# A change to a kernel

A Trainium2 kernel in raw Bass for eight cores. Each change is traced through the code before it is run; then its result is given, and at the end why.

## The inputs

From the reference program:

~~~python
kernel_name = 'mk_dlrm_tower_d1_rec_r8_9563c3'
~~~

The reference program's inputs, by name, type and shape, before any split over the cores:

~~~text
dense_ctx: float32 [2048, 16]
ids: int32 [2048, 39]
tbl_0: float32 [125000, 16]
tbl_1: float32 [125000, 16]
tbl_2: float32 [1250, 16]
tbl_3: float32 [12500, 16]
tbl_4: float32 [12500, 16]
tbl_5: float32 [12500, 16]
tbl_6: float32 [1000, 16]
tbl_7: float32 [125000, 16]
tbl_8: float32 [12500, 16]
tbl_9: float32 [125000, 16]
tbl_10: float32 [1250, 16]
tbl_11: float32 [1250, 16]
tbl_12: float32 [125000, 16]
tbl_13: float32 [1250, 16]
tbl_14: float32 [12500, 16]
tbl_15: float32 [125000, 16]
tbl_16: float32 [1000, 16]
tbl_17: float32 [125000, 16]
tbl_18: float32 [1250, 16]
tbl_19: float32 [125000, 16]
tbl_20: float32 [125000, 16]
tbl_21: float32 [1000, 16]
tbl_22: float32 [1250, 16]
tbl_23: float32 [12500, 16]
tbl_24: float32 [12500, 16]
tbl_25: float32 [1250, 16]
tbl_26: float32 [12500, 16]
tbl_27: float32 [1250, 16]
tbl_28: float32 [1250, 16]
tbl_29: float32 [1000, 16]
tbl_30: float32 [1250, 16]
tbl_31: float32 [125000, 16]
tbl_32: float32 [1250, 16]
tbl_33: float32 [12500, 16]
tbl_34: float32 [1250, 16]
tbl_35: float32 [1000, 16]
tbl_36: float32 [1250, 16]
tbl_37: float32 [1250, 16]
tbl_38: float32 [125000, 16]
W_top1: float32 [272, 512]
b_top1: float32 [512]
W_top2: float32 [512, 256]
b_top2: float32 [256]
W_top3: float32 [256, 1]
L0_rec_w0: float32 [39, 39, 128]
L0_rec_w1: float32 [39, 64, 128]
L0_rec_w2: float32 [39, 64, 128]
L0_rec_b0: float32 [128]
L0_rec_b1: float32 [128]
L0_rec_b2: float32 [128]
~~~

## The kernel

This version passes the check below. Parts that the changes do not touch are left out, as marked.

~~~python
from collections import namedtuple
from contextlib import ExitStack
import concourse.bass as bass
from concourse import mybir
F32 = mybir.dt.float32
F32R = mybir.dt.float32r
I32 = mybir.dt.int32
ALU = mybir.AluOpType
ACT = mybir.ActivationFunctionType
AX_X = mybir.AxisListType.X
CORES = 8
P = 128
FIELDS = 39
D = 16
S = 128
HALF = S // 2
ROWS = 256
CHUNKS = 16
CHUNK_ROWS = [ROWS // CHUNKS] * CHUNKS
ROW0 = [sum(CHUNK_ROWS[:c]) for c in range(CHUNKS)]
RW = CHUNK_ROWS[0]
W = RW * D
JT = 3
T0 = 7
ROWS0 = JT * FIELDS
LAST0 = (JT - 1) * FIELDS
PARTS0 = [range(0, 4), range(4, T0)]
XROWS = 64
TK = 20
GT = 5
PARTS = TK // GT
SPLIT = [3, 2, 3, 2]
MAX_SPLIT = max(SPLIT)
SPLITS = sum(SPLIT)
WHOLES = TK - SPLITS
SPLIT_TILES = [(layer, (part + 1) * GT - SPLIT[part] + at) for layer in (1, 2) for part in range(PARTS) for at in range(SPLIT[part])]
WHOLE_TILES = [(layer, part * GT + at) for layer in (1, 2) for part in range(PARTS) for at in range(GT - SPLIT[part])]
PRODS = 5
HIGHS = 5
LOWS = 5
AHEAD = 3
FILLS = PARTS * GT // 2
SLOTS = AHEAD * PARTS
LAG = 2
STEP = P // RW
LOOKUPS = -(-FIELDS // STEP)
N_LOOKUPS = CHUNKS * LOOKUPS
LOOKUP0 = [c * LOOKUPS for c in range(CHUNKS)]
AGAIN = -(-(JT * T0 - 1) // STEP)
GATHER_FIRST = 15
UNDER_WAY = [LOOKUPS, 2, 2]
GATHER_EACH = 16
WARM = 24
BRIDGE = 20
Group = namedtuple("Group", "layer chunk part")
def lookups(c):
    return [(f0, min(STEP, FIELDS - f0)) for f0 in range(0, FIELDS, STEP)]
SEL0 = STEP * LOOKUPS
SEL_W = HALF + FIELDS + SEL0
PICK_W = FIELDS + (JT - 1) * T0 + T0 - 1
PAIRED = HALF + FIELDS
SEL_PARTS = 7
def sequence():
    order = [Group(0, 0, part) for part in range(len(PARTS0))]
    for c in range(CHUNKS):
        order += [Group(1, c, part) for part in range(PARTS)]
        after = [Group(0, c + 1, part) for part in range(len(PARTS0))] if c + 1 < CHUNKS else []
        if c in (1, 2):
            order += [Group(2, c - 1, part) for part in range(2)] + after + [Group(2, c - 1, part) for part in range(2, PARTS)]
        else:
            order += after + [Group(2, c - 1, part) for part in range(PARTS if c else 0)]
    return order + [Group(2, CHUNKS - 1, part) for part in range(PARTS)]
GROUPS = sequence()
INDEX = {g: n for n, g in enumerate(GROUPS)}
def first_of(layer, c):
    return INDEX[Group(layer, c, 0)]
def last_of(layer, c):
    return INDEX[Group(layer, c, (len(PARTS0) if layer == 0 else PARTS) - 1)]
SUBS = [n for n, g in enumerate(GROUPS) if g.layer]
SUB_OF = {n: s for s, n in enumerate(SUBS)}
def is_stacked(part):
    return part == PARTS - 1
def subs_until(n):
    return sum(m <= n for m in SUBS)
def tiles_in(g):
    return len(PARTS0[g.part]) if g.layer == 0 else GT
def split_at(layer, part):
    return (layer - 1) * SPLITS + sum(SPLIT[:part])
def whole_at(layer, part):
    return (layer - 1) * WHOLES + sum(GT - many for many in SPLIT[:part])
def build(nc, dense_t_in, ids, table, w0_fwd, w0_swp, w12, small, wt1, wt2, out):
# ... lines 92 to 95 left out
    with ctx:
        def sb(name, shape, dt=F32):
            return ctx.enter_context(nc.sbuf_tensor(name, shape, dt))
        def bank(name):
            return ctx.enter_context(nc.psum_tensor(name, [P, 512], F32))
        def sem(name):
            return ctx.enter_context(nc.semaphore(name))
        x0_rows = nc.dram_tensor("x0_rows", (CHUNKS * XROWS * W,), F32, kind="Internal")
        w0_sb = sb("w0_sb", [P, T0, S])
        w_whole = sb("w_whole", [P, 2 * WHOLES, S])
        w_high = sb("w_high", [P, 2 * SPLITS, S], F32R)
        w_low = sb("w_low", [P, 2 * SPLITS, S], F32R)
# ... lines 108 to 111 left out
        x0_three = sb("x0_three", [P, 2, W])
        xh = sb("xh", [P, SLOTS, GT, W])
        prod = sb("prod", [P, PRODS, GT, W])
        high = sb("high", [P, HIGHS, MAX_SPLIT + 1, W], F32R)
        low = sb("low", [P, LOWS, MAX_SPLIT, W], F32R)
# ... lines 117 to 126 left out
        wt2_sb = top[2][:, 0:M1 * H2].rearrange("p (k m) -> p k m", m=H2)
        ident = sb("ident", [P, P])
        sel_sb = sb("sel_sb", [P, SEL_W + PICK_W + RW])
        x0_two = sb("x0_two", [PAIRED, W], F32R)
        h1 = pair0[:, 0, 0:M1, :]
        h2 = pair0[:, 0, M1:M1 + M2, :]
        y_sb = pair0[0:1, 1, 0, :]
# ... lines 134 to 136 left out
        bt2_sb = small_sb[:, 3 + M1:3 + M1 + M2]
        wt3_sb = small_sb[:, 3 + M1 + M2:3 + M1 + 2 * M2].unsqueeze(2)
        PIECES = 2
        stage = [xh[:, 2 * PARTS + i].rearrange("p t w -> p (t w)")[:, 0:SPLITS * S]
                 .rearrange("p (t s) -> p t s", s=S) for i in range(PIECES)]
        placed = xh[:, PARTS]
        picks = low[0:PAIRED].rearrange("p s t w -> p (s t w)")
        pick_xh, pick_pair = picks[:, 0:TK * P], picks[:, TK * P:TK * P + (T0 + 1) * ROWS0]
        w0_swapped = prod[:, PRODS - 1].rearrange("p t w -> p (t w)")[:, 0:T0 * S].rearrange("p (t s) -> p t s", s=S)
        z0, z1, x0_ps, xk1 = bank("z0"), bank("z1"), bank("x0_ps"), bank("xk1")
        late = ctx.enter_context(nc.psum_tensor("z2_xk2", [P, 4 * 512], F32))
        z2 = [late[:, i * 512:(i + 1) * 512] for i in range(2)]
        xk2 = [late[:, i * 512:(i + 1) * 512] for i in range(2, 4)]
        fill_ps = [b[:, 0:2 * W] for b in (x0_ps, z1, xk1, z2[0], z2[1], xk2[0], xk2[1])]
        FILL_BANK = [0, 1, 2, 3, 4, 5, 6, 0, 3, 4]
        FIRST_FILLS = 3
        first_pairs = late[0:ROWS0, 0:T0 * W].rearrange("p (t w) -> p t w", w=W)
        h1_ps = [b[:, 0:ROWS] for b in (z0, z1, xk1, x0_ps)]
        h2_ps = [b[:, 0:ROWS] for b in xk2]
        y_ps = z0[0:1, ROWS:2 * ROWS]
# ... lines 157 to 167 left out
        s_placed = sem("lookups_placed")
        s_x0col = sem("x0_columns")
        s_x0high = sem("x0_high_ready")
        s_x0low = sem("x0_low_ready")
        s_spread = sem("first_pairs_spread")
        s_three0 = sem("first_x0_three_ready")
        s_fillps = sem("xh_spread")
        s_fill = sem("xh_filled")
        s_small = sem("small_loaded")
        s_w0zero = sem("w0_zeroed")
        s_w0sum = sem("w0_summed")
        s_whigh = sem("w_high_ready")
        s_wlow = sem("w_low_ready")
# ... lines 181 to 186 left out
        s_x0ps = sem("x0_ps_ready")
# ... lines 188 to 193 left out
        s_lowsum = sem("lows_summed")
        s_z = [sem(f"z{layer}_read") for layer in range(3)]
# ... lines 196 to 206 left out
        def x0_at(c, field):
            return (c * XROWS + field) * W
        def xh_slot(c, part):
            return (c * PARTS + part) % SLOTS
        def halves(part):
            many = GT - is_stacked(part)
            pieces = [(0, 0, 2 * part * GT, GT), (HALF, 0, (2 * part + 1) * GT, many)]
            return pieces + [(HALF, many, 2 * part * GT + many, 1)] * (many < GT)
        def xh_loads(c, part):
            return 16 * len(halves(part)) * (c // AHEAD + (c % AHEAD > 0))
        def loads_of(c):
            return (c + 1) // 2
        def z_of(layer, c):
            return (z0, z1, z2[c % 2])[layer][:, 0:W]
        def prod_tiles(n):
            g = GROUPS[n]
            return prod[0:ROWS0 if g.layer == 0 else P, n % PRODS, 0:tiles_in(g), :]
        def prod_sub(s):
            return prod[:, SUBS[s] % PRODS, GT - SPLIT[GROUPS[SUBS[s]].part]:GT, :]
        def high_sub(s):
            part = GROUPS[SUBS[s]].part
            first = MAX_SPLIT + 1 - SPLIT[part] if is_stacked(part) else 0
            return high[:, s % HIGHS, first:first + SPLIT[part], :]
        def low_sub(s):
            return low[:, s % LOWS, 0:SPLIT[GROUPS[SUBS[s]].part], :]
        def piece(i):
            return slice(i * SPLITS, (i + 1) * SPLITS)
        @block.sync
        def _(sp):
            for i, some in enumerate((slice(0, LOOKUPS), slice(LOOKUPS, N_LOOKUPS))):
                sp.dma_start(ids_sb[:, :, some], ids[:, :, some]).then_inc(s_ids[i], 16)
            sp.dma_start(w0_sb[0:ROWS0], w0_fwd).then_inc(s_w0, 16)
            sp.dma_start(w0_swapped[0:ROWS0], w0_swp).then_inc(s_w0, 16)
            def load_stage(i, part):
                first, last = i * SPLITS, (i + 1) * SPLITS - 1
                if part == 0:
                    sp.dma_start(stage[i][:, 0:GT], w12[:, first:first + GT, :]).then_inc(s_stage[i][0], 16)
                    return
                sp.dma_start(stage[i][:, GT:SPLITS - 1], w12[:, first + GT:last, :]).then_inc(s_stage[i][1], 16)
                for lo in (0, HALF):
                    sp.dma_start(stage[i][lo:lo + HALF, SPLITS - 1:SPLITS], w12[0:HALF, last:last + 1, :]
                                 ).then_inc(s_stage[i][1], 16)
            def load_whole(i, part):
                at = slice(i * WHOLES + part * GT, i * WHOLES + (part + 1) * GT)
                sp.dma_start(w_whole[:, at, :], w12[:, 2 * SPLITS + at.start:2 * SPLITS + at.stop, :]
                             ).then_inc(s_whole[i][part], 16)
# ... lines 253 to 267 left out
            load_whole(1, 1)
            def store_x0(c):
                for n in range(LOOKUP0[c], LOOKUP0[c] + LOOKUPS):
                    if n < GATHER_FIRST:
                        sp.wait_ge(s_first[n], 16)
                if LOOKUP0[c] + LOOKUPS > GATHER_FIRST:
                    sp.wait_ge(s_gather[c], 16 * (LOOKUP0[c] + LOOKUPS - max(LOOKUP0[c], GATHER_FIRST)))
                full, used = LOOKUPS - 1, RW * lookups(c)[-1][1]
                for field, n0, n1, rows in ((0, 0, full, P), (0, full, LOOKUPS, used), (FIELDS, 0, AGAIN, P)):
                    sp.dma_start(bass.AP(x0_rows, x0_at(c, field) + n0 * P * D, [[D, rows], [P * D, n1 - n0], [1, D]]),
                                 emb[0:rows, LOOKUP0[c] + n0:LOOKUP0[c] + n1, :]).then_inc(s_x0[c % 2], 16)
            def wait_stored(c):
                sp.wait_ge(s_x0[c % 2], 16 * 3 * loads_of(c))
            def load_pair0(c):
                wait_stored(c)
                if c >= 2:
                    sp.wait_ge(s_prod, last_of(0, c - 2) + 1)
                    if c > 2:
                        sp.wait_ge(s_x0ps, c - 2)
                for j in range(JT):
                    sp.dma_start(x0_three[j * FIELDS:(j + 1) * FIELDS, c % 2, :],
                                 bass.AP(x0_rows, x0_at(c, 0), [[W, FIELDS], [1, W]])).then_inc(s_three[c % 2], 16)
                for j in range(JT):
                    sp.dma_start(pair0[j * FIELDS:(j + 1) * FIELDS, c % 2],
                                 bass.AP(x0_rows, x0_at(c, j * T0), [[W, FIELDS], [1, T0 * W]])
                                 ).then_inc(s_pair0[c % 2], 16)
            def load_xh(c, part):
                slot = xh_slot(c, part)
                for lo, t, field, many in halves(part):
                    sp.dma_start(xh[lo:lo + HALF, slot, t:t + many, :],
                                 bass.AP(x0_rows, x0_at(c, field), [[0, HALF], [1, many * W]])
                                 ).then_inc(s_xh[slot], 16)
            store_x0(1)
            for c in range(1, AHEAD):
                load_pair0(c)
                sp.wait_ge(s_x0col, 1)
                if c == AHEAD - 1:
                    sp.wait_ge(s_wlow, PIECES)
                for part in range(PARTS):
                    if part == PARTS // 2:
                        store_x0(c + 1)
                    load_xh(c, part)
            for c in range(3, CHUNKS):
                load_pair0(c)
                if c + 1 < CHUNKS:
                    store_x0(c + 1)
                for part in range(PARTS):
                    sp.wait_ge(s_prod, INDEX[Group(2, c - AHEAD, part)] + 1)
                    load_xh(c, part)
            for part in range(3):
                sp.wait_ge(s_prod, INDEX[Group(2, CHUNKS - AHEAD, part)] + 1)
                if part == 0:
                    sp.dma_start(wt1_sb, wt1[0:2 * P, :].rearrange("(k p) m -> p k m", p=P)).then_inc(s_top, 16)
# ... lines 321 to 328 left out
        def _(pool):
            def look_up(at):
                pool.indirect_dma_start(emb[:, at, :], None, table,
                                        bass.IndirectOffsetOnAxis(ap=rows_sb[:, at:at + 1], axis=0)
                                        ).then_inc(s_gather[at // LOOKUPS] if at >= GATHER_FIRST else s_first[at], 16)
            pool.memset(ident[:], 0.0).then_inc(s_ident, 1)
            pool.wait_ge(s_ident, 1)
            pool.affine_select(ident[:], ident[:], [[-1, P]], ALU.not_equal, 1.0, base=0, channel_multiplier=1
                               ).then_inc(s_ident, 1)
            for i, some in enumerate((slice(0, LOOKUPS), slice(LOOKUPS, N_LOOKUPS))):
                pool.wait_ge(s_ids[i], 16)
                pool.tensor_tensor(rows_sb[:, some], ids_sb[:, 0, some], ids_sb[:, 1, some], ALU.add).then_inc(s_rows, 1)
                pool.wait_ge(s_rows, i + 1)
                for n in range(some.start, min(some.stop, GATHER_FIRST)):
                    if n >= LOOKUPS:
                        pool.wait_ge(s_first[n - UNDER_WAY[n // LOOKUPS]], 16)
                    look_up(n)
            at = GATHER_FIRST
            for s in range(len(SUBS)):
                pool.wait_ge(s_high, s + 1)
                if s == 0:
                    pool.wait_ge(s_fillps, FILLS)
                    pool.wait_ge(s_hzero, 1)
                if s >= LOWS:
                    pool.wait_ge(s_lowsum, s - LOWS + 1)
                pool.tensor_tensor(low_sub(s), prod_sub(s), high_sub(s).bitcast(F32), ALU.subtract).then_inc(s_low, 1)
                if at < N_LOOKUPS and (s < GATHER_EACH or s % (2 * PARTS) < LOOKUPS):
                    look_up(at)
                    at += 1
        @block.scalar
        def _(act):
# ... lines 360 to 363 left out
            def pick_from(first, pattern):
                return bass.AP(sel_sb, SEL_W + first, [[SEL_W + PICK_W + RW, PAIRED]] + pattern)
            act.activation(pick_pair[:, 0:ROWS0].rearrange("p (j f) -> p j f", f=FIELDS),
                           pick_from(0, [[0, JT], [1, FIELDS]]), ACT.Copy).then_inc(s_pick, 1)
            act.activation(pick_pair[:, ROWS0:].rearrange("p (t j f) -> p t j f", j=JT, f=FIELDS),
                           pick_from(0, [[1, T0], [T0, JT], [1, FIELDS]]), ACT.Copy).then_inc(s_pick, 1)
            for part in range(PARTS):
                act.activation(pick_xh[:, part * GT * P:(part + 1) * GT * P]
                               .rearrange("p (t h k) -> p t h k", h=2, k=HALF),
                               pick_from(2 * part * GT, [[1, GT], [GT, 2], [0, HALF]]), ACT.Copy).then_inc(s_pickxh, 1)
            act.wait_ge(s_pickxh, PARTS)
            act.activation(pick_xh[:, (TK - 1) * P:].rearrange("p (h k) -> p h k", k=HALF),
                           pick_from(2 * (PARTS - 1) * GT + GT - 1, [[0, 2], [0, HALF]]), ACT.Copy).then_inc(s_pickxh, 1)
            def fill(i):
                act.wait_ge(s_fillps, i + 1)
                act.activation(xh[:, 0:PARTS].rearrange("p s t w -> p (s t w)")[:, 2 * i * W:2 * (i + 1) * W],
                               fill_ps[FILL_BANK[i]], ACT.Copy).then_inc(s_fill, 1)
            def split_weights(i):
                act.wait_ge(s_stage[i][0], 16)
                act.wait_ge(s_stage[i][1], 3 * 16)
                act.activation(w_high[:, piece(i), :], stage[i], ACT.Copy).then_inc(s_whigh, 1)
            act.activation(high[0:HALF, :, MAX_SPLIT, :], sel_sb[0:HALF, 0:1].unsqueeze(2).broadcast_to([HALF, HIGHS, W]),
                           ACT.Copy).then_inc(s_hzero, 1)
            act.wait_ge(s_x0col, 1)
            act.activation(x0_two[:], z1[0:PAIRED, 0:W], ACT.Copy).then_inc(s_x0high, 1)
            act.wait_ge(s_spread, 1)
            act.activation(x0_three[0:ROWS0, 0, :], x0_ps[0:ROWS0, 0:W], ACT.Copy).then_inc(s_three0, 1)
            for i in range(FIRST_FILLS):
                fill(i)
            split_weights(0)
            act.wait_ge(s_small, 2 * 16)
            def relu(dst, layer, c, lo, hi):
                return act.activation(dst, z_of(layer, c)[lo:hi], ACT.Relu, bias=bias_sb[lo:hi, layer:layer + 1])
            def copy_x0(c):
                act.wait_ge(s_three[c % 2], 16 * JT * loads_of(c))
                act.wait_ge(s_prod, last_of(0, c - 1) + 1)
                if c == 1:
                    act.wait_ge(s_fill, FILLS)
                act.activation(x0_ps[0:ROWS0, 0:W], x0_three[0:ROWS0, c % 2, :], ACT.Copy).then_inc(s_x0ps, 1)
            def activate0(c):
                act.wait_ge(s_main, last_of(0, c) + 1)
                if c == 0:
                    act.wait_ge(s_fill, FIRST_FILLS)
                else:
                    act.wait_ge(s_prod, last_of(1, c - 1) + 1)
                relu(xk1[0:HALF, 0:W], 0, c, 0, HALF)
                relu(xk1[HALF:S, 0:W], 0, c, 0, HALF).then_inc(s_xk1, 1)
                if c >= 2:
                    act.wait_ge(s_red01, c - 1)
                relu(direct01[0:HALF, c % 2, :], 0, c, HALF, S).then_inc(s_z[0], 1)
            def activate1(c):
                act.wait_ge(s_lowsum, subs_until(last_of(1, c)))
                if c >= 2:
                    act.wait_ge(s_prod, last_of(2, c - 2) + 1)
                relu(xk2[c % 2][0:HALF, 0:W], 1, c, 0, HALF)
                relu(xk2[c % 2][HALF:S, 0:W], 1, c, 0, HALF).then_inc(s_xk2, 1)
                relu(direct01[HALF:S, c % 2, :], 1, c, HALF, S).then_inc(s_z[1], 1)
            def activate2(c):
                act.wait_ge(s_lowsum, subs_until(last_of(2, c)))
                if c >= 2:
                    act.wait_ge(s_red2, c - 1)
                relu(direct2[:, c % 2, :], 2, c, 0, S).then_inc(s_z[2], 1)
            for n, g in enumerate(GROUPS):
                if g.layer:
                    s = SUB_OF[n]
                    if n == first_of(1, 1):
                        activate1(0)
                    act.wait_ge(s_prod, n + 1)
                    if s >= HIGHS:
                        act.wait_ge(s_main, SUBS[s - HIGHS] + 1)
                        act.wait_ge(s_low, s - HIGHS + 1)
                    both = SPLIT[g.part] - is_stacked(g.part)
                    if is_stacked(g.part):
                        act.activation(high_sub(s)[HALF:P, both, :], prod_sub(s)[HALF:P, both, :], ACT.Copy)
                    act.activation(high_sub(s)[:, 0:both, :], prod_sub(s)[:, 0:both, :], ACT.Copy).then_inc(s_high, 1)
                for c in range(CHUNKS):
                    if c and n == first_of(0, c) - (3 if c > 1 else 1):
                        copy_x0(c)
                    if n == min(last_of(0, c) + LAG, first_of(1, c) - 1):
                        activate0(c)
                        if c == 0:
                            for i in range(FIRST_FILLS, FILLS):
                                fill(i)
                    if c == 0 and n == last_of(1, 0):
                        split_weights(1)
                    if c and n == min(last_of(1, c) + LAG + 2, first_of(2, c) - 1):
                        activate1(c)
                    if n == min(last_of(2, c) + LAG + 2, len(GROUPS) - 1):
# ... lines 452 to 458 left out
            act.wait_ge(s_y, 1)
            act.activation(y_sb, y_ps, ACT.Copy).then_inc(s_ya, 1)
        @block.vector
        def _(dve):
            def place(n):
                rows = P if n < LOOKUPS - 1 else RW * lookups(0)[-1][1]
                dve.wait_ge(s_first[n], 16)
                dve.tensor_tensor(placed[0:rows, n, :].rearrange("p (b d) -> p b d", d=D),
                                  emb[0:rows, n, :].unsqueeze(1).broadcast_to([rows, RW, D]),
                                  own_row[0:rows].unsqueeze(2).broadcast_to([rows, RW, D]), ALU.mult
                                  ).then_inc(s_placed, 1)
            def low_weights(i):
                dve.wait_ge(s_whigh, i + 1)
                dve.tensor_tensor(w_low[:, piece(i), :], stage[i], w_high[:, piece(i), :].bitcast(F32),
                                  ALU.subtract).then_inc(s_wlow, 1)
            dve.memset(sel_sb[:], 0.0).then_inc(s_selzero, 1)
            dve.wait_ge(s_selzero, 1)
            dve.wait_ge(s_ident, 2)
            for dst, groups in ((own_row, "p (g b) -> p b g"), (sel_sb[:, SEL0:SEL0 + STEP], "p (g b) -> p g b"),
                                (sel_sb[:, SEL0 + HALF:SEL0 + HALF + STEP], "p (g b) -> p g b")):
                dve.tensor_reduce(dst, ident[:].rearrange(groups, b=RW), AX_X, ALU.add).then_inc(s_sel, 1)
            for lo, hi in ((0, HALF), (HALF, PAIRED)):
                for at in range(0, PICK_W, FIELDS):
# ... lines 482 to 484 left out
            dve.wait_ge(s_sel, SEL_PARTS)
            for n in range(LOOKUPS):
                place(n)
            dve.wait_ge(s_x0high, 1)
            dve.tensor_tensor(x0_two[HALF:PAIRED], z1[HALF:PAIRED, 0:W], x0_two[HALF:PAIRED].bitcast(F32),
                              ALU.subtract).then_inc(s_x0low, 1)
            dve.wait_ge(s_w0, 32)
            dve.memset(w0_swapped[0:FIELDS, 0, :], 0.0).then_inc(s_w0zero, 1)
            dve.wait_ge(s_w0zero, 1)
            dve.tensor_tensor(w0_sb[0:ROWS0], w0_sb[0:ROWS0], w0_swapped[0:ROWS0], ALU.add).then_inc(s_w0sum, 1)
            dve.wait_ge(s_w0sum, 1)
            def multiply(n):
                g = GROUPS[n]
                many = tiles_in(g)
                if g.layer == 0 and g.chunk == 0:
                    dve.wait_ge(s_spread, 2 + g.part)
                    dve.wait_ge(s_three0, 1)
                    tiles = PARTS0[g.part]
                    rows, one = ROWS0, first_pairs[:, tiles[0]:tiles[0] + many, :]
                    other = x0_three[0:ROWS0, 0, :]
                elif g.layer == 0:
                    dve.wait_ge(s_pair0[g.chunk % 2], 16 * JT * loads_of(g.chunk))
                    dve.wait_ge(s_x0ps, g.chunk)
                    tiles = PARTS0[g.part]
                    rows, one = ROWS0, pair0[0:ROWS0, g.chunk % 2, tiles[0]:tiles[0] + many, :]
                    other = x0_ps[0:ROWS0, 0:W]
                else:
                    slot = xh_slot(g.chunk, g.part)
                    rows, one = P, xh[:, slot]
                    if g.chunk:
                        dve.wait_ge(s_xh[slot], xh_loads(g.chunk, g.part))
                    else:
                        dve.wait_ge(s_fill, -(-GT * (g.part + 1) // 2))
                    dve.wait_ge((None, s_xk1, s_xk2)[g.layer], g.chunk + 1)
                    other = (None, xk1, xk2[g.chunk % 2])[g.layer][:, 0:W]
                if n >= PRODS:
                    dve.wait_ge(s_main, n - PRODS + 1)
                    if subs_until(n - PRODS):
                        dve.wait_ge(s_low, subs_until(n - PRODS))
                dve.tensor_tensor(prod_tiles(n), one, other.unsqueeze(1).broadcast_to([rows, many, W]),
                                  ALU.mult).then_inc(s_prod, 1)
            def reduce01(c):
                dve.wait_ge(s_z[0], c + 1)
                dve.wait_ge(s_z[1], c + 1)
                dve.tensor_reduce(sum01[:, ROW0[c]:ROW0[c] + RW],
                                  direct01[:, c % 2, :].rearrange("s (b d) -> s b d", d=D), AX_X, ALU.add
                                  ).then_inc(s_red01, 1)
            def reduce2(c):
                dve.wait_ge(s_z[2], c + 1)
                dve.tensor_reduce(sum2[:, ROW0[c]:ROW0[c] + RW],
                                  direct2[:, c % 2, :].rearrange("s (b d) -> s b d", d=D), AX_X, ALU.add
                                  ).then_inc(s_red2, 1)
            for n in range(len(GROUPS)):
                multiply(n)
                if n == last_of(0, 0):
                    low_weights(0)
                if n == last_of(1, 0):
                    low_weights(1)
                for c in range(CHUNKS):
                    if n == min(last_of(1, c) + LAG + 5, len(GROUPS) - 1):
# ... lines 545 to 548 left out
        def _(pe):
            def sum_main(n):
                g = GROUPS[n]
                acc = z_of(g.layer, g.chunk)
                first = g.part == 0
                free = g.chunk - 1 if g.layer == 2 else g.chunk
                if first and free > 0:
                    pe.wait_ge(s_z[g.layer], free)
                pe.wait_ge(s_prod, n + 1)
                if g.layer == 0:
                    for at, t in enumerate(PARTS0[g.part]):
                        rows = LAST0 if t == T0 - 1 else ROWS0
                        mm = pe.matmul(acc, w0_sb[0:rows, t, :], prod_tiles(n)[0:rows, at, :],
                                       start=first, stop=t == T0 - 1)
                        first = False
                    mm.then_inc(s_main, 1)
                    return
                many = GT - SPLIT[g.part]
                if g.chunk == 0 and first:
                    for part in range(2):
                        pe.wait_ge(s_whole[g.layer - 1][part], 16)
                    pe.wait_ge(s_wlow, g.layer)
                for at in range(many):
                    pe.matmul(acc, w_whole[:, whole_at(g.layer, g.part) + at, :],
                              prod_tiles(n)[:, at, :], start=first, stop=False)
                    first = False
                s = SUB_OF[n]
                pe.wait_ge(s_high, s + 1)
                for at in range(SPLIT[g.part] - is_stacked(g.part)):
                    for w in (w_high, w_low):
                        mm = pe.matmul(acc, w[:, split_at(g.layer, g.part) + at, :], high_sub(s)[:, at, :],
                                       start=False, stop=False)
                mm.then_inc(s_main, 1)
            def sum_lows(n):
                g = GROUPS[n]
                if g.layer == 0:
                    return
                s = SUB_OF[n]
                pe.wait_ge(s_low, s + 1)
                for at in range(SPLIT[g.part]):
                    mm = pe.matmul(z_of(g.layer, g.chunk), w_high[:, split_at(g.layer, g.part) + at, :],
                                   low_sub(s)[:, at, :], start=False, stop=False)
                if is_stacked(g.part):
                    mm = pe.matmul(z_of(g.layer, g.chunk), w_low[:, split_at(g.layer, g.part) + at, :],
                                   low_sub(s)[:, at, :], start=False, stop=True)
                mm.then_inc(s_lowsum, 1)
            def mlp_dense():
                pe.wait_ge(s_small, 2 * 16)
                pe.wait_ge(s_top, 3 * 16)
                pe.wait_ge(s_z[0], CHUNKS)
                pe.wait_ge(s_z[1], CHUNKS)
                for m in range(M1):
                    pe.matmul(h1_ps[m], wt1d_sb[:, m * P:(m + 1) * P], dense_t[:], start=True, stop=False)
            def spread(dst, picked):
                return pe.matmul(dst, picked, x0_two[:], start=True, stop=True)
            def fill(i):
                for at in range(2):
                    t = 2 * i + at
                    mm = spread(fill_ps[FILL_BANK[i]][:, at * W:(at + 1) * W], pick_xh[:, t * P:(t + 1) * P])
                mm.then_inc(s_fillps, 1)
            pe.wait_ge(s_ident, 2)
            for _ in range(WARM):
                pe.matmul(xk1[:, 0:P], ident[:], ident[:], start=True, stop=True)
            pe.wait_ge(s_pick, 2)
            pe.wait_ge(s_sel, SEL_PARTS)
            for n in range(LOOKUPS):
                pe.wait_ge(s_placed, n + 1)
                rows = P if n < LOOKUPS - 1 else RW * lookups(0)[-1][1]
                mm = pe.matmul(z1[0:PAIRED, 0:W], sel_sb[0:rows, SEL0 - n * STEP:SEL0 - n * STEP + PAIRED],
                               placed[0:rows, n, :], start=n == 0, stop=n == LOOKUPS - 1)
            mm.then_inc(s_x0col, 1)
            pe.wait_ge(s_x0low, 1)
            spread(x0_ps[0:ROWS0, 0:W], pick_pair[:, 0:ROWS0]).then_inc(s_spread, 1)
            for tiles in PARTS0:
                for t in tiles:
                    mm = spread(first_pairs[:, t, :], pick_pair[:, (t + 1) * ROWS0:(t + 2) * ROWS0])
                mm.then_inc(s_spread, 1)
            pe.wait_ge(s_pickxh, PARTS + 1)
            for i in range(FIRST_FILLS):
                if FILL_BANK[i] == 0:
                    pe.wait_ge(s_three0, 1)
                fill(i)
            pe.wait_ge(s_w0sum, 1)
# ... lines 632 to 635 left out
            for i in range(FIRST_FILLS + 2 * len(PARTS0), FILLS):
                pe.wait_ge(s_fill, FILL_BANK.index(FILL_BANK[i]) + 1)
                fill(i)
            for _ in range(BRIDGE):
                pe.matmul(z1[:, 0:P], ident[:], ident[:], start=True, stop=True)
            for n, g in enumerate(GROUPS):
                if n == first_of(2, CHUNKS - 1):
                    for late in range(n - LAG, n):
                        sum_lows(late)
                    mlp_dense()
                if n > last_of(0, 0):
                    sum_main(n)
                if n >= LAG and not first_of(2, CHUNKS - 1) <= n < first_of(2, CHUNKS - 1) + LAG:
                    sum_lows(n - LAG)
            for late in range(len(GROUPS) - LAG, len(GROUPS)):
                sum_lows(late)
# ... lines 652 to 655 left out
            for m in range(M1):
                cols = slice(m * P, (m + 1) * P)
                pe.matmul(h1_ps[m], wt1_sb[:, 1, cols], sum2[:], start=False, stop=True).then_inc(s_h1, 1)
            for m in range(M2):
                for k in range(M1):
                    pe.wait_ge(s_h1a, k + 1)
                    mm = pe.matmul(h2_ps[m], wt2_sb[:, k, m * P:(m + 1) * P], h1[:, k, :],
                                   start=k == 0, stop=k == M1 - 1)
                mm.then_inc(s_h2, 1)
            for k in range(M2):
                pe.wait_ge(s_h2a, k + 1)
                mm = pe.matmul(y_ps, wt3_sb[:, k, :], h2[:, k, :], start=k == 0, stop=k == M2 - 1)
            mm.then_inc(s_y, 1)
def kernel(**inputs):
# ... lines 670 to 689 left out
    tiles = {layer: inputs[f"L0_rec_w{layer}"].reshape(FIELDS * HALF, S)[tile_row] for layer in (1, 2)}
# ... lines 691 to 702 left out
    for core in range(CORES):
# ... lines 704 to 707 left out
    aps = [nc.dram_tensor(f"in_{name}_dram", a.shape, mybir.dt.from_np(a.dtype), kind="ExternalInput").ap()
           for name, a in maps[0].items()]
    out = nc.dram_tensor("out_0_dram", (ROWS, 1), F32, kind="ExternalOutput").ap()
# ... lines 711 to 715 left out
~~~

## The check

Each version is built for the chip and then run in the instruction-level simulator with its race detector on. The run must end, and the outputs must be finite and agree with the reference within bounds. A version can fail by a data race, a semaphore race, a deadlock, NaN or inf, wrong values, a read of memory that it has not written, or a refusal by the build. The simulator fills memory that was never written with NaN and refuses most reads of bytes that still belong to an earlier tile.

## Change 1, to the kernel above

~~~diff
--- before.py
+++ after.py
@@ -51,7 +51,7 @@
 UNDER_WAY = [LOOKUPS, 2, 2]
 GATHER_EACH = 16
 WARM = 24
-BRIDGE = 20
+BUILT = 2
 Group = namedtuple("Group", "layer chunk part")
 def lookups(c):
     return [(f0, min(STEP, FIELDS - f0)) for f0 in range(0, FIELDS, STEP)]
@@ -127,7 +127,8 @@
         wt2_sb = top[2][:, 0:M1 * H2].rearrange("p (k m) -> p k m", m=H2)
         ident = sb("ident", [P, P])
         sel_sb = sb("sel_sb", [P, SEL_W + PICK_W + RW])
-        x0_two = sb("x0_two", [PAIRED, W], F32R)
+        x0_two = sb("x0_two", [PAIRED, BUILT, W], F32R)
+        pick_pair = sb("pick_pair", [PAIRED, (T0 + 1) * ROWS0], F32R)
         h1 = pair0[:, 0, 0:M1, :]
         h2 = pair0[:, 0, M1:M1 + M2, :]
         y_sb = pair0[0:1, 1, 0, :]
@@ -137,11 +138,10 @@
         bt2_sb = small_sb[:, 3 + M1:3 + M1 + M2]
         wt3_sb = small_sb[:, 3 + M1 + M2:3 + M1 + 2 * M2].unsqueeze(2)
         PIECES = 2
-        stage = [xh[:, 2 * PARTS + i].rearrange("p t w -> p (t w)")[:, 0:SPLITS * S]
-                 .rearrange("p (t s) -> p t s", s=S) for i in range(PIECES)]
+        stage = [xh[:, slot].rearrange("p t w -> p (t w)")[:, 0:SPLITS * S].rearrange("p (t s) -> p t s", s=S)
+                 for slot in (2 * PARTS, 3 * PARTS - 1)]
         placed = xh[:, PARTS]
-        picks = low[0:PAIRED].rearrange("p s t w -> p (s t w)")
-        pick_xh, pick_pair = picks[:, 0:TK * P], picks[:, TK * P:TK * P + (T0 + 1) * ROWS0]
+        pick_xh = [w[0:PAIRED, SPLITS + part * GT:SPLITS + (part + 1) * GT, :] for w in (w_high, w_low) for part in range(2)]
         w0_swapped = prod[:, PRODS - 1].rearrange("p t w -> p (t w)")[:, 0:T0 * S].rearrange("p (t s) -> p t s", s=S)
         z0, z1, x0_ps, xk1 = bank("z0"), bank("z1"), bank("x0_ps"), bank("xk1")
         late = ctx.enter_context(nc.psum_tensor("z2_xk2", [P, 4 * 512], F32))
@@ -150,6 +150,7 @@
         fill_ps = [b[:, 0:2 * W] for b in (x0_ps, z1, xk1, z2[0], z2[1], xk2[0], xk2[1])]
         FILL_BANK = [0, 1, 2, 3, 4, 5, 6, 0, 3, 4]
         FIRST_FILLS = 3
+        NEXT_BANK = [0, 3, 4, 5, 6, 0, 3, 4, 5, 6]
         first_pairs = late[0:ROWS0, 0:T0 * W].rearrange("p (t w) -> p t w", w=W)
         h1_ps = [b[:, 0:ROWS] for b in (z0, z1, xk1, x0_ps)]
         h2_ps = [b[:, 0:ROWS] for b in xk2]
@@ -173,6 +174,7 @@
         s_three0 = sem("first_x0_three_ready")
         s_fillps = sem("xh_spread")
         s_fill = sem("xh_filled")
+        s_filldve = sem("xh_filled_by_dve")
         s_small = sem("small_loaded")
         s_w0zero = sem("w0_zeroed")
         s_w0sum = sem("w0_summed")
@@ -213,9 +215,9 @@
             pieces = [(0, 0, 2 * part * GT, GT), (HALF, 0, (2 * part + 1) * GT, many)]
             return pieces + [(HALF, many, 2 * part * GT + many, 1)] * (many < GT)
         def xh_loads(c, part):
-            return 16 * len(halves(part)) * (c // AHEAD + (c % AHEAD > 0))
+            return 16 * len(halves(part)) * (c // AHEAD + (c % AHEAD >= BUILT))
         def loads_of(c):
-            return (c + 1) // 2
+            return c // 2
         def z_of(layer, c):
             return (z0, z1, z2[c % 2])[layer][:, 0:W]
         def prod_tiles(n):
@@ -229,6 +231,9 @@
             return high[:, s % HIGHS, first:first + SPLIT[part], :]
         def low_sub(s):
             return low[:, s % LOWS, 0:SPLIT[GROUPS[SUBS[s]].part], :]
+        x0col_ps = [z1[0:PAIRED, 0:W], z0[0:PAIRED, 0:W]]
+        def fill_to(c, i):
+            return xh[:, c * PARTS:(c + 1) * PARTS].rearrange("p s t w -> p (s t w)")[:, 2 * i * W:2 * (i + 1) * W]
         def piece(i):
             return slice(i * SPLITS, (i + 1) * SPLITS)
         @block.sync
@@ -282,8 +287,8 @@
                 wait_stored(c)
                 if c >= 2:
                     sp.wait_ge(s_prod, last_of(0, c - 2) + 1)
-                    if c > 2:
-                        sp.wait_ge(s_x0ps, c - 2)
+                    if c > 3:
+                        sp.wait_ge(s_x0ps, c - 3)
                 for j in range(JT):
                     sp.dma_start(x0_three[j * FIELDS:(j + 1) * FIELDS, c % 2, :],
                                  bass.AP(x0_rows, x0_at(c, 0), [[W, FIELDS], [1, W]])).then_inc(s_three[c % 2], 16)
@@ -297,16 +302,15 @@
                     sp.dma_start(xh[lo:lo + HALF, slot, t:t + many, :],
                                  bass.AP(x0_rows, x0_at(c, field), [[0, HALF], [1, many * W]])
                                  ).then_inc(s_xh[slot], 16)
-            store_x0(1)
-            for c in range(1, AHEAD):
-                load_pair0(c)
-                sp.wait_ge(s_x0col, 1)
-                if c == AHEAD - 1:
-                    sp.wait_ge(s_wlow, PIECES)
-                for part in range(PARTS):
-                    if part == PARTS // 2:
-                        store_x0(c + 1)
-                    load_xh(c, part)
+            store_x0(2)
+            load_pair0(2)
+            sp.wait_ge(s_wlow, 1)
+            load_xh(2, 0)
+            load_xh(2, 1)
+            store_x0(3)
+            load_xh(2, 2)
+            sp.wait_ge(s_wlow, PIECES)
+            load_xh(2, 3)
             for c in range(3, CHUNKS):
                 load_pair0(c)
                 if c + 1 < CHUNKS:
@@ -347,7 +351,6 @@
             for s in range(len(SUBS)):
                 pool.wait_ge(s_high, s + 1)
                 if s == 0:
-                    pool.wait_ge(s_fillps, FILLS)
                     pool.wait_ge(s_hzero, 1)
                 if s >= LOWS:
                     pool.wait_ge(s_lowsum, s - LOWS + 1)
@@ -368,26 +371,33 @@
             act.activation(pick_pair[:, ROWS0:].rearrange("p (t j f) -> p t j f", j=JT, f=FIELDS),
                            pick_from(0, [[1, T0], [T0, JT], [1, FIELDS]]), ACT.Copy).then_inc(s_pick, 1)
             for part in range(PARTS):
-                act.activation(pick_xh[:, part * GT * P:(part + 1) * GT * P]
-                               .rearrange("p (t h k) -> p t h k", h=2, k=HALF),
+                act.activation(pick_xh[part].rearrange("p t (h k) -> p t h k", k=HALF),
                                pick_from(2 * part * GT, [[1, GT], [GT, 2], [0, HALF]]), ACT.Copy).then_inc(s_pickxh, 1)
             act.wait_ge(s_pickxh, PARTS)
-            act.activation(pick_xh[:, (TK - 1) * P:].rearrange("p (h k) -> p h k", k=HALF),
+            act.activation(pick_xh[PARTS - 1][:, GT - 1, :].rearrange("p (h k) -> p h k", k=HALF),
                            pick_from(2 * (PARTS - 1) * GT + GT - 1, [[0, 2], [0, HALF]]), ACT.Copy).then_inc(s_pickxh, 1)
             def fill(i):
                 act.wait_ge(s_fillps, i + 1)
-                act.activation(xh[:, 0:PARTS].rearrange("p s t w -> p (s t w)")[:, 2 * i * W:2 * (i + 1) * W],
-                               fill_ps[FILL_BANK[i]], ACT.Copy).then_inc(s_fill, 1)
+                act.activation(fill_to(0, i), fill_ps[FILL_BANK[i]], ACT.Copy).then_inc(s_fill, 1)
+            def fill_next(i):
+                act.wait_ge(s_fillps, FILLS + i + 1)
+                act.activation(fill_to(1, i), fill_ps[NEXT_BANK[i]], ACT.Copy).then_inc(s_fill, 1)
+            def high_x0(c):
+                act.wait_ge(s_x0col, c + 1)
+                act.activation(x0_two[:, c, :], x0col_ps[c], ACT.Copy).then_inc(s_x0high, 1)
+            def copy_three(c):
+                act.wait_ge(s_spread, 3 * c + 1)
+                act.activation(x0_three[0:ROWS0, c, :], x0_ps[0:ROWS0, 0:W], ACT.Copy).then_inc(s_three0, 1)
             def split_weights(i):
+                if i:
+                    act.wait_ge(s_fillps, BUILT * FILLS)
                 act.wait_ge(s_stage[i][0], 16)
                 act.wait_ge(s_stage[i][1], 3 * 16)
                 act.activation(w_high[:, piece(i), :], stage[i], ACT.Copy).then_inc(s_whigh, 1)
             act.activation(high[0:HALF, :, MAX_SPLIT, :], sel_sb[0:HALF, 0:1].unsqueeze(2).broadcast_to([HALF, HIGHS, W]),
                            ACT.Copy).then_inc(s_hzero, 1)
-            act.wait_ge(s_x0col, 1)
-            act.activation(x0_two[:], z1[0:PAIRED, 0:W], ACT.Copy).then_inc(s_x0high, 1)
-            act.wait_ge(s_spread, 1)
-            act.activation(x0_three[0:ROWS0, 0, :], x0_ps[0:ROWS0, 0:W], ACT.Copy).then_inc(s_three0, 1)
+            high_x0(0)
+            copy_three(0)
             for i in range(FIRST_FILLS):
                 fill(i)
             split_weights(0)
@@ -397,8 +407,8 @@
             def copy_x0(c):
                 act.wait_ge(s_three[c % 2], 16 * JT * loads_of(c))
                 act.wait_ge(s_prod, last_of(0, c - 1) + 1)
-                if c == 1:
-                    act.wait_ge(s_fill, FILLS)
+                if c == BUILT:
+                    act.wait_ge(s_filldve, FILLS // 2)
                 act.activation(x0_ps[0:ROWS0, 0:W], x0_three[0:ROWS0, c % 2, :], ACT.Copy).then_inc(s_x0ps, 1)
             def activate0(c):
                 act.wait_ge(s_main, last_of(0, c) + 1)
@@ -427,7 +437,9 @@
                 if g.layer:
                     s = SUB_OF[n]
                     if n == first_of(1, 1):
+                        act.wait_ge(s_filldve, FILLS // 2)
                         activate1(0)
+                        split_weights(1)
                     act.wait_ge(s_prod, n + 1)
                     if s >= HIGHS:
                         act.wait_ge(s_main, SUBS[s - HIGHS] + 1)
@@ -436,16 +448,21 @@
                     if is_stacked(g.part):
                         act.activation(high_sub(s)[HALF:P, both, :], prod_sub(s)[HALF:P, both, :], ACT.Copy)
                     act.activation(high_sub(s)[:, 0:both, :], prod_sub(s)[:, 0:both, :], ACT.Copy).then_inc(s_high, 1)
+                if n == first_of(1, 0):
+                    high_x0(1)
+                if n == first_of(1, 0) + 2:
+                    copy_three(1)
+                if n == last_of(0, 1):
+                    for i in range(0, FILLS, 2):
+                        fill_next(i)
                 for c in range(CHUNKS):
-                    if c and n == first_of(0, c) - (3 if c > 1 else 1):
+                    if c >= BUILT and n == first_of(0, c) - 3:
                         copy_x0(c)
                     if n == min(last_of(0, c) + LAG, first_of(1, c) - 1):
                         activate0(c)
                         if c == 0:
                             for i in range(FIRST_FILLS, FILLS):
                                 fill(i)
-                    if c == 0 and n == last_of(1, 0):
-                        split_weights(1)
                     if c and n == min(last_of(1, c) + LAG + 2, first_of(2, c) - 1):
                         activate1(c)
                     if n == min(last_of(2, c) + LAG + 2, len(GROUPS) - 1):
@@ -461,9 +478,11 @@
         @block.vector
         def _(dve):
             def place(n):
-                rows = P if n < LOOKUPS - 1 else RW * lookups(0)[-1][1]
+                rows = P if n % LOOKUPS < LOOKUPS - 1 else RW * lookups(0)[-1][1]
                 dve.wait_ge(s_first[n], 16)
-                dve.tensor_tensor(placed[0:rows, n, :].rearrange("p (b d) -> p b d", d=D),
+                if n >= LOOKUPS:
+                    dve.wait_ge(s_x0col, 1)
+                dve.tensor_tensor(placed[0:rows, n % LOOKUPS, :].rearrange("p (b d) -> p b d", d=D),
                                   emb[0:rows, n, :].unsqueeze(1).broadcast_to([rows, RW, D]),
                                   own_row[0:rows].unsqueeze(2).broadcast_to([rows, RW, D]), ALU.mult
                                   ).then_inc(s_placed, 1)
@@ -485,9 +504,14 @@
             dve.wait_ge(s_sel, SEL_PARTS)
             for n in range(LOOKUPS):
                 place(n)
-            dve.wait_ge(s_x0high, 1)
-            dve.tensor_tensor(x0_two[HALF:PAIRED], z1[HALF:PAIRED, 0:W], x0_two[HALF:PAIRED].bitcast(F32),
-                              ALU.subtract).then_inc(s_x0low, 1)
+            def low_x0(c):
+                dve.wait_ge(s_x0high, c + 1)
+                dve.tensor_tensor(x0_two[HALF:PAIRED, c, :], x0col_ps[c][HALF:PAIRED], x0_two[HALF:PAIRED, c, :].bitcast(F32),
+                                  ALU.subtract).then_inc(s_x0low, 1)
+            def fill_next(i):
+                dve.wait_ge(s_fillps, FILLS + i + 1)
+                dve.tensor_copy(fill_to(1, i), fill_ps[NEXT_BANK[i]]).then_inc(s_filldve, 1)
+            low_x0(0)
             dve.wait_ge(s_w0, 32)
             dve.memset(w0_swapped[0:FIELDS, 0, :], 0.0).then_inc(s_w0zero, 1)
             dve.wait_ge(s_w0zero, 1)
@@ -496,25 +520,29 @@
             def multiply(n):
                 g = GROUPS[n]
                 many = tiles_in(g)
-                if g.layer == 0 and g.chunk == 0:
-                    dve.wait_ge(s_spread, 2 + g.part)
-                    dve.wait_ge(s_three0, 1)
+                if g.layer == 0 and g.chunk < BUILT:
+                    dve.wait_ge(s_spread, 3 * g.chunk + 2 + g.part)
+                    dve.wait_ge(s_three0, g.chunk + 1)
                     tiles = PARTS0[g.part]
                     rows, one = ROWS0, first_pairs[:, tiles[0]:tiles[0] + many, :]
-                    other = x0_three[0:ROWS0, 0, :]
+                    other = x0_three[0:ROWS0, g.chunk, :]
                 elif g.layer == 0:
                     dve.wait_ge(s_pair0[g.chunk % 2], 16 * JT * loads_of(g.chunk))
-                    dve.wait_ge(s_x0ps, g.chunk)
+                    dve.wait_ge(s_x0ps, g.chunk - 1)
                     tiles = PARTS0[g.part]
                     rows, one = ROWS0, pair0[0:ROWS0, g.chunk % 2, tiles[0]:tiles[0] + many, :]
                     other = x0_ps[0:ROWS0, 0:W]
                 else:
                     slot = xh_slot(g.chunk, g.part)
                     rows, one = P, xh[:, slot]
-                    if g.chunk:
+                    filled = -(-GT * (g.part + 1) // 2)
+                    if g.chunk >= BUILT:
                         dve.wait_ge(s_xh[slot], xh_loads(g.chunk, g.part))
+                    elif g.chunk:
+                        dve.wait_ge(s_fill, FILLS + (filled + 1) // 2)
+                        dve.wait_ge(s_filldve, filled // 2)
                     else:
-                        dve.wait_ge(s_fill, -(-GT * (g.part + 1) // 2))
+                        dve.wait_ge(s_fill, filled)
                     dve.wait_ge((None, s_xk1, s_xk2)[g.layer], g.chunk + 1)
                     other = (None, xk1, xk2[g.chunk % 2])[g.layer][:, 0:W]
                 if n >= PRODS:
@@ -538,7 +566,17 @@
                 multiply(n)
                 if n == last_of(0, 0):
                     low_weights(0)
-                if n == last_of(1, 0):
+                    for at in range(LOOKUPS, 2 * LOOKUPS - 2):
+                        place(at)
+                if n == first_of(1, 0):
+                    for at in range(2 * LOOKUPS - 2, 2 * LOOKUPS):
+                        place(at)
+                if n == first_of(1, 0) + 2:
+                    low_x0(1)
+                if n == last_of(0, 1):
+                    for i in range(1, FILLS, 2):
+                        fill_next(i)
+                if n == first_of(1, 1) + 1:
                     low_weights(1)
                 for c in range(CHUNKS):
                     if n == min(last_of(1, c) + LAG + 5, len(GROUPS) - 1):
@@ -599,30 +637,40 @@
                 pe.wait_ge(s_z[1], CHUNKS)
                 for m in range(M1):
                     pe.matmul(h1_ps[m], wt1d_sb[:, m * P:(m + 1) * P], dense_t[:], start=True, stop=False)
-            def spread(dst, picked):
-                return pe.matmul(dst, picked, x0_two[:], start=True, stop=True)
-            def fill(i):
+            def spread(c, dst, picked):
+                return pe.matmul(dst, picked, x0_two[:, c, :], start=True, stop=True)
+            def spread_xh(c, i, dst):
                 for at in range(2):
                     t = 2 * i + at
-                    mm = spread(fill_ps[FILL_BANK[i]][:, at * W:(at + 1) * W], pick_xh[:, t * P:(t + 1) * P])
+                    mm = spread(c, dst[:, at * W:(at + 1) * W], pick_xh[t // GT][:, t % GT, :])
                 mm.then_inc(s_fillps, 1)
+            def fill(i):
+                spread_xh(0, i, fill_ps[FILL_BANK[i]])
+            def fill_next(i):
+                if i >= GT:
+                    pe.wait_ge(s_filldve if i % 2 == 0 else s_fill, (i - GT) // 2 + 1 + (i % 2) * FILLS)
+                spread_xh(1, i, fill_ps[NEXT_BANK[i]])
+            def sum_x0(c):
+                for n in range(LOOKUPS):
+                    pe.wait_ge(s_placed, c * LOOKUPS + n + 1)
+                    rows = P if n < LOOKUPS - 1 else RW * lookups(0)[-1][1]
+                    mm = pe.matmul(x0col_ps[c], sel_sb[0:rows, SEL0 - n * STEP:SEL0 - n * STEP + PAIRED],
+                                   placed[0:rows, n, :], start=n == 0, stop=n == LOOKUPS - 1)
+                mm.then_inc(s_x0col, 1)
+            def spread_x0(c):
+                pe.wait_ge(s_x0low, c + 1)
+                spread(c, x0_ps[0:ROWS0, 0:W], pick_pair[:, 0:ROWS0]).then_inc(s_spread, 1)
+                for tiles in PARTS0:
+                    for t in tiles:
+                        mm = spread(c, first_pairs[:, t, :], pick_pair[:, (t + 1) * ROWS0:(t + 2) * ROWS0])
+                    mm.then_inc(s_spread, 1)
             pe.wait_ge(s_ident, 2)
             for _ in range(WARM):
                 pe.matmul(xk1[:, 0:P], ident[:], ident[:], start=True, stop=True)
             pe.wait_ge(s_pick, 2)
             pe.wait_ge(s_sel, SEL_PARTS)
-            for n in range(LOOKUPS):
-                pe.wait_ge(s_placed, n + 1)
-                rows = P if n < LOOKUPS - 1 else RW * lookups(0)[-1][1]
-                mm = pe.matmul(z1[0:PAIRED, 0:W], sel_sb[0:rows, SEL0 - n * STEP:SEL0 - n * STEP + PAIRED],
-                               placed[0:rows, n, :], start=n == 0, stop=n == LOOKUPS - 1)
-            mm.then_inc(s_x0col, 1)
-            pe.wait_ge(s_x0low, 1)
-            spread(x0_ps[0:ROWS0, 0:W], pick_pair[:, 0:ROWS0]).then_inc(s_spread, 1)
-            for tiles in PARTS0:
-                for t in tiles:
-                    mm = spread(first_pairs[:, t, :], pick_pair[:, (t + 1) * ROWS0:(t + 2) * ROWS0])
-                mm.then_inc(s_spread, 1)
+            sum_x0(0)
+            spread_x0(0)
             pe.wait_ge(s_pickxh, PARTS + 1)
             for i in range(FIRST_FILLS):
                 if FILL_BANK[i] == 0:
@@ -636,8 +684,6 @@
             for i in range(FIRST_FILLS + 2 * len(PARTS0), FILLS):
                 pe.wait_ge(s_fill, FILL_BANK.index(FILL_BANK[i]) + 1)
                 fill(i)
-            for _ in range(BRIDGE):
-                pe.matmul(z1[:, 0:P], ident[:], ident[:], start=True, stop=True)
             for n, g in enumerate(GROUPS):
                 if n == first_of(2, CHUNKS - 1):
                     for late in range(n - LAG, n):
@@ -645,6 +691,21 @@
                     mlp_dense()
                 if n > last_of(0, 0):
                     sum_main(n)
+                if n == first_of(1, 0):
+                    pe.wait_ge(s_z[0], 1)
+                    sum_x0(1)
+                if n == first_of(1, 0) + 1:
+                    pe.wait_ge(s_fill, FILLS)
+                    spread_x0(1)
+                if n == first_of(1, 0) + 2:
+                    pe.wait_ge(s_three0, 2)
+                    fill_next(0)
+                if g.layer == 0 and g.chunk == 1:
+                    for i in range(1 + 2 * g.part, 3 + 2 * g.part):
+                        fill_next(i)
+                if n == last_of(0, 1):
+                    for i in range(GT, FILLS):
+                        fill_next(i)
                 if n >= LAG and not first_of(2, CHUNKS - 1) <= n < first_of(2, CHUNKS - 1) + LAG:
                     sum_lows(n - LAG)
             for late in range(len(GROUPS) - LAG, len(GROUPS)):
~~~

### Trace

1. Hunks in order:
- `BRIDGE` goes, `BUILT = 2` comes.
- `x0_two` gains a chunk axis; `pick_pair` becomes its own tensor.
- `stage[1]` moves from xh slot 9 to 11; `pick_xh` moves from `low` into tiles 10..19 of `w_high` and `w_low`.
- `NEXT_BANK`, `s_filldve`, `x0col_ps` (z1, z0) and `fill_to` are new.
- `xh_loads`, `loads_of` and the `s_x0ps` counts shift.
- SP: chunk 1 is no longer stored or loaded.
- Pool: the `s_fillps` wait goes.
- ACT, DVE and PE build chunk 1 on chip: `sum_x0(1)`, `high_x0(1)`, `low_x0(1)`, `spread_x0(1)`, `copy_three(1)`, `fill_next`.
- `split_weights(1)` and `low_weights(1)` move later.

2. Numbers. STEP = 8, LOOKUPS = 5, FILLS = 10, ROWS0 = 117, PAIRED = 103. Groups: n=0,1 layer 0 chunk 0; 2..5 layer 1 chunk 0; 6,7 layer 0 chunk 1; 8..11 layer 1 chunk 1; 12,13 layer 2 chunk 0; 14,15 layer 0 chunk 2; 18..21 layer 1 chunk 2.

3. Space and shapes. Growth is 8·117·4 = 3744 B plus 1024 B. The printed large tensors sum to about 166 KB; pair0, emb and the small buffers are declared in omitted lines, so no full total can be formed, but about 46 KB remains for them under the Trainium skill's 208 KiB usable figure. `pick_xh` parts are [103, 5, 128], four of them for 20 tiles, indexed `t // GT`, `t % GT`: the old tile order is kept. `fill_to` spans 4·5·256 = 5120 = 10·512 columns. `tensor_copy` from PSUM to SBUF on the vector engine is legal; DMA and Pool gain no PSUM operand.

4. Chunk 1 placement. DVE runs `place(5..7)` after multiply(1) and `place(8..9)` after multiply(2), into slot 4, columns 0..4 by `n % LOOKUPS`. Could it overwrite chunk 0's placed rows under PE? `dve.wait_ge(s_x0col, 1)` comes first, and that increment sits on the last matmul of `sum_x0(0)`. Lookups 5..14 are issued by Pool before its `s_high` loop, so `s_first[n]` arrives.

5. z0 reuse. PE at n=2, after `sum_main(2)`, does `pe.wait_ge(s_z[0], 1)`, so ACT has finished reading z0 for chunk 0. `sum_x0(1)` waits `s_placed` 6..10. ACT `high_x0(1)` at n=2 wants s_x0col 2, and DVE `low_x0(1)` wants s_x0high 2. Next z0 write: `sum_main(6)`, behind s_prod ≥ 7; multiply(6) follows low_x0(1) in DVE order and needs s_spread 5, which needs s_x0low 2. Both readers are finished.

6. Is there a cycle? PE n=3 waits s_x0low 2, issued by DVE after multiply(4). multiply(4) needs s_fill 8 and s_xk1, with no PRODS wait (4 < 5). ACT's fills 3..9 are at n=1. ACT n=2 posts `s_high` before high_x0(1), so sum_main(2) is not blocked. ACT n=3,4 post their highs before `copy_three(1)`, which wants s_spread 4. PE n=4 then gets s_three0 2. The chain moves.

7. PSUM for `spread_x0(1)`: x0_ps and four late banks. Preceding `s_fill` ≥ 10 covers fills 7, 8, 9 and all earlier bank readers; chunk 0's pairs were consumed before s_prod 3. Tiles 0..3 fill z2[0], z2[1] exactly, tiles 4..6 the xk2 banks, so multiply(6) on part 0 (s_spread 5) cannot meet PE's part 1 writes in one bank.

8. fill_next. Fill 0 writes x0_ps after s_three0 2. Fills 1, 2 write z2[0], z2[1] after s_prod 7; fills 3, 4 write xk2 after s_prod 8. Second use: i=5 waits s_fill 11 (ACT fill 0); i=6 s_filldve 1 (fill 1); i=7 s_fill 12 (fill 2); i=8 s_filldve 2 (fill 3); i=9 s_fill 13 (fill 4). Each names exactly the previous reader. Consumers wait s_fillps 10+i+1 in PE order. Two start=True matmuls in a bank only clear bits, as the skill's PSUM page states, so the left half survives.

9. Consumers of chunk 1's xh. filled = 3, 5, 8, 10 gives s_fill 12, 13, 14, 15 and s_filldve 1, 2, 4, 5. Fills 0..2 are two ACT and one DVE; 0..4 three and two; 0..7 four each. Each semaphore has one incrementing engine.

10. Does fill_next overwrite placed rows in slot 4 too soon? Its s_fillps 11 comes after `sum_x0(1)` in PE's in-order matmul completion.

11. xk2[0] is rewritten by activate1(0) at ACT n=8, behind `act.wait_ge(s_filldve, FILLS // 2)`, with ACT's own fill 8 earlier in its strict FIFO. Its s_lowsum 4 needs sum_lows(5), which PE reaches after fill 9; those fills wait only on ACT n=7 and DVE after multiply(7). No cycle. z2[0] is next written at n=12, after sum_main(8) waited s_z[1] 1, hence after all fills. x0_ps is next written by copy_x0(2) at n=11, again behind s_filldve 5.

12. Weights. `split_weights(1)` overwrites picks in w_high after s_fillps 20; low_weights(1) overwrites those in w_low after s_whigh 2. Layer 2's first sum at n=12 waits s_wlow 2. DVE reaches low_weights(1) after multiply(9), which does not need it.

13. SP. Slot 8 is loaded after s_wlow 1, slot 11 after s_wlow 2; these are the two stages. `store_x0(3)` waits gathers 15..19, which Pool issues at s=0..4; s=4 needs high of n=8, independent of chunk 2 loads. The removed s_x0col wait guarded slot 4, now first loaded by SP for chunk 4, behind s_prod of layer 2 chunk 1.

14. Counts. loads_of(2)=1, (3)=1, (4)=2, (15)=7, matching parities without chunks 0 and 1. xh_loads: c=2,3,4 give one, c=5 two, c=15 five. `s_x0ps` first rises at copy_x0(2): multiply asks c-1, load_pair0(4) asks 1, protecting x0_three[:,0]; load_pair0(3) is held by s_prod 8, after multiply(7) read x0_three[:,1].

15. Removed waits. Pool's s_fillps wait served the picks in `low`; neither pick lives there now. BRIDGE had written only dummy z1 values. Without it, sum_main(2) overwrites fill 1's z1 data only after multiply(2), which waited s_fill 3.

16. The omitted PE lines for n=0,1 and the omitted stage loads are not shown; the visible names they would use keep their meaning. The riskiest access is the overwriting of picks by split_weights(1), closed by `act.wait_ge(s_fillps, BUILT * FILLS)`. No fault was found in the printed lines, so a pass is forecast.

Verdict before the run: it passes the check (chance of passing: 86 in 100).

### Result

The version failed with a data race.

~~~text
RaceCondition: Single-core race (core 0)
WRITE(z2_xk2) without proper synchronization with prior op READ(z2_xk2) which is Activation instruction #38, but this WRITE is only synchronized with Activation instructions through #36.
Prior Instruction I-1162 : ACT Activation wait:S[xh_spread]>=19 out=[dt.float32@xh_set+9216:[[15360, 128], [1, 512]]] in=[dt.float32@z2_xk2_set+1024:[[2048, 128], [1, 512]], 0, 1, 0] func=ActivationFunctionType.Copy  update:S[xh_filled]++1
Current Instruction I-1170 : ACT Activation wait:S[lows_summed]>=4 out=[dt.float32@z2_xk2_set+1024:[[2048, 64], [1, 256]]] in=[dt.float32@z1_set:[[512, 64], [1, 256]], dt.float32@small_sb_set+1:[[11, 64], [1, 1]], 1, 0] func=ActivationFunctionType.Relu 
~~~

## Trying a fix

The prior instruction is ACT `fill_next(8)`: it waits `xh_spread` 19 (10 + 8 + 1) and reads bank 5, `xk2[0]`, at offset 1024 of `z2_xk2`. The current one is the first `relu` of `activate1(0)`, waiting `lows_summed` 4 and writing that bank. Both run on ACT, but issue order does not prove the read finished. `s_filldve` 5 counts only DVE fills. The proof reaching `activate1(0)` stops at `s_fill` 13, taken by PE before fill 9: fills 0, 2, 4. Number #36 is thus fill 4, and #38 fill 8. The changed `NEXT_BANK` use and unguarded call expose this. A repair can wait for all five ACT fills: `s_fill` 15, before `activate1(0)`. Fill 0's `x0_ps` reuse is already ordered through PE and DVE fill 5.

~~~diff
--- before.py
+++ after.py
@@ -438,4 +438,5 @@
                     s = SUB_OF[n]
                     if n == first_of(1, 1):
+                        act.wait_ge(s_fill, FILLS + FILLS // 2)
                         act.wait_ge(s_filldve, FILLS // 2)
                         activate1(0)
~~~

The ten first fills and five ACT fills of chunk 1 raise `s_fill` to exactly 15, and all are issued before n=8, so the wait can be met and adds no cycle. It orders fill 8 before `xk2[0]` is rewritten, and fill 4 before `xk2[1]` is. No space or count changes. The remaining risk is a second race hidden behind this one, perhaps in the left-out lines; the printed reuses of `z0`, `x0_ps` and `z2` appear ordered. Chance of passing: 86 in 100.

The patched version passed the check.

The run confirms that with the added wait the check finds no race and that the run ends with correct values; the patched version was not run on a chip. The patch cures the fault: 15 is the smallest count that covers fill 8. It gives up only the freedom to start `activate1(0)` while that copy is unfinished. The forecast's order of fill 4 before `xk2[1]` already existed, through PE's `s_fill` 13. The printed code shows no other place to mend.

## Why change 1 failed

The rule, from the message, is that an earlier place on ACT's queue does not order a write after a read; a wait or an explicit drain must. Before the change `copy_x0(1)`, at n=5, held `act.wait_ge(s_fill, FILLS)`, which covered ACT's own fills before `activate1(0)`.

Harm on a chip is not run and unclear. The Trainium skill's ScalarE page says back-to-back ACTIVATEs overlap by about 93 ns, but here the three relus of `activate0(1)`, at n=7, stand between the two. The stale data measured on the VectorE page are reads after writes, not this write after a read.

The trace in hindsight. Step 11 went wrong. It reached the exact pair and closed it with "ACT's own fill 8 earlier in its strict FIFO", taking queue order for completion. The other line it cited, `act.wait_ge(s_filldve, FILLS // 2)`, counts DVE's fills 1, 3, 5, 7, 9 and none of ACT's.

Step 8 had already listed PE's waits, ending at `s_fill` 13. Carrying that into step 11 would have shown that `s_lowsum` 4 covers ACT only through fill 4.

The removed lines were a second sign. The change replaced the `s_fill` wait in `copy_x0` with waits on `s_filldve` alone. Step 15, on removed waits, passed over it. Step 16 then named the overwriting of the picks as the riskiest access, though that one had its own semaphore wait and the write to `xk2[0]` had none for ACT's fill 8.

To carry over. When a change splits copies out of PSUM between ScalarE and VectorE, check that a later ScalarE write to a bank waits on a count raised by ScalarE's own last read of it or by a later ScalarE compute instruction, directly or through another engine, or that an explicit drain of ScalarE stands between; the other engine's count and queue order did not satisfy the detector here.
